# A change to a kernel

A Trainium2 kernel in raw Bass. Each change is traced through the code before it is run; then its result is given, and at the end why.

## The inputs

From the reference program:

~~~python
kernel_name = 'mk_seq_preln_d1_jaxref_r2_1cf509'
_drawn_inputs = setup_inputs
def setup_inputs(seed: int=0):
    np.random.seed(seed)
    _w = jnp.asarray
    def _L0_attn_setup():
        import jax, jax.numpy as jnp
        import numpy as np
        key = jax.random.key(seed)
        ks = jax.random.split(key, 5)
        B, S, D = (2, 1024, 512)
        scale = 0.02
        return {'x': jax.random.normal(ks[0], (B, S, D), dtype=jnp.float32), 'q_proj_weight': jax.random.normal(ks[1], (D, D), dtype=jnp.float32) * scale, 'k_proj_weight': jax.random.normal(ks[2], (D, D), dtype=jnp.float32) * scale, 'v_proj_weight': jax.random.normal(ks[3], (D, D), dtype=jnp.float32) * scale, 'o_proj_weight': jax.random.normal(ks[4], (D, D), dtype=jnp.float32) * scale}
    _L0_attn_in = _L0_attn_setup()
    def _L0_ffn_setup():
        import jax, jax.numpy as jnp
        import numpy as np
        FP8_MAX = 448.0
        def quant_fp8(x):
            amax = jnp.max(jnp.abs(x)).astype(jnp.float32)
            scale = jnp.minimum(FP8_MAX / jnp.maximum(amax, 1e-12), FP8_MAX)
            x_fp8 = jnp.clip(x * scale, -FP8_MAX, FP8_MAX).astype(jnp.float8_e4m3fn)
            return (x_fp8, 1.0 / scale)
        key = jax.random.key(seed)
        k1, k2, k3 = jax.random.split(key, 3)
        B, S, IN, OUT = (4, 4096, 512, 512)
        input = jax.random.normal(k1, (B, S, IN), dtype=jnp.float32)
        bound = 1.0 / np.sqrt(IN)
        weight = jax.random.uniform(k2, (OUT, IN), dtype=jnp.float32, minval=-bound, maxval=bound)
        bias = jax.random.uniform(k3, (OUT,), dtype=jnp.float32, minval=-bound, maxval=bound)
        return {'input': input, 'weight': weight, 'bias': bias}
    _L0_ffn_in = _L0_ffn_setup()
    _d = {'L0_attn_x': _L0_attn_in['x'], 'L0_attn_q_proj_weight': _L0_attn_in['q_proj_weight'], 'L0_attn_k_proj_weight': _L0_attn_in['k_proj_weight'], 'L0_attn_v_proj_weight': _L0_attn_in['v_proj_weight'], 'L0_attn_o_proj_weight': _L0_attn_in['o_proj_weight'], 'L0_ffn_weight': _L0_ffn_in['weight'], 'L0_ffn_bias': _L0_ffn_in['bias']}
    _x0 = _d['L0_attn_x']
    _d['L0_attn_x'] = jax.random.normal(jax.random.fold_in(jax.random.key(seed), 1), (8, 1024, 512), dtype=_x0.dtype)
    del _x0
    return _d
def setup_inputs(seed=0):
    import zlib
    import numpy as np
    out = dict(_drawn_inputs(seed))
    spreads = {}
    factors = {'L0_attn_q_proj_weight': 8.0,
     'L0_attn_k_proj_weight': 8.0,
     'L0_attn_v_proj_weight': 2.849,
     'L0_attn_o_proj_weight': 2.816,
     'L0_ffn_bias': 4.124}
    for name, (base, spread) in spreads.items():
        noise = np.random.default_rng([zlib.crc32(name.encode()), seed]).standard_normal(out[name].shape)
        drawn = base * np.exp(spread * noise) if base else spread * noise
        out[name] = jnp.asarray(drawn.astype(out[name].dtype))
    for name, factor in factors.items():
        out[name] = (out[name] * factor).astype(out[name].dtype)
    return out
~~~

## The kernel

This version passes the check below. Parts that the changes do not touch are left out, as marked.

~~~python
from contextlib import ExitStack
import concourse.bass as bass
from concourse import mybir
F32 = mybir.dt.float32
F32R = mybir.dt.float32r
BF16 = mybir.dt.bfloat16
U32 = mybir.dt.uint32
ALU = mybir.AluOpType
ACT = mybir.ActivationFunctionType
AX = mybir.AxisListType
B, S, D = 8, 1024, 512
HEADS = 16
HD = D // HEADS
P = 128
GH = P // HD
G = HEADS // GH
KC = D // P
QT = S // P
HALF = 512
TPH = HALF // P
TILES = B * QT
SCALE = HD ** -0.5
EPS = 1e-5
NEG = -3.0e38
MASKED = -1.0e30
KROWS = 3 * HD
STEPS = [(0, kt) for kt in range(TPH)] + [(1, kt) for kt in range(QT)]
NS = len(STEPS)
FIRST = (0, TPH)
LAST = (TPH - 1, NS - 1)
def first_column(s):
    qc, kt = STEPS[s]
    return max(0, kt - TPH * qc) * P
# ... lines 34 to 39 left out
MAX_UNITS = []
for half_of_q in range(2):
    for h in range(GH):
        for qt in range(half_of_q * TPH, (half_of_q + 1) * TPH):
            for kc in range(half_of_q + 1):
                last = kc == qt // TPH
# ... lines 46 to 115 stand in the diff
LAST_ITEMS, _ = counted(batch_order(False))
LAST_LN = {place: next(f for kind, g, i, f, *_ in items if (kind, i) == ("LB", QT - 1))
           for place, items in ((-1, FIRST_ITEMS), (G - 1, ITEMS))}
def build_kernel(nc, x, wq, wk, wv, wo, ffn_w, ffn_b, out):
    x_t = x.rearrange("b (t p) d -> (b t) p d", p=P)
# ... lines 121 to 126 stand in the diff
            return where.enter_context(nc.sbuf_tensor(name, shape, dt))
        def pb(where, name, shape, dt=F32):
            return where.enter_context(nc.psum_tensor(name, shape, dt))
        def sem(name):
            return ctx.enter_context(nc.semaphore(name))
        ident = sb(ctx, "ident", [P, P])
        ident_bf = sb(ctx, "ident_bf", [P, P], BF16)
# ... lines 134 to 140 stand in the diff
        w_rows = sb(mem, "w_rows", [P, 4, KC, D])
        w_high = sb(mem, "w_high", [P, 3, KC, D], F32R)
        w_low = sb(mem, "w_low", [P, 3, KC, D], F32R)
        bank = pb(mem, "w_bank", [P, 2, D])
# ... lines 145 to 149 left out
        with nc.Block() as block:
# ... lines 151 to 184 left out
            def _(act):
                for n, (w, c) in enumerate(units):
                    act.wait_ge(turned, n + 1)
                    to = w_high[:, w, c] if w < 3 else wo_T[:, c]
                    nc.scalar.activation(to, bank[:, n % 2], ACT.Copy).then_inc(high_out, 1)
            @block.vector
            def _(dve):
                for n, (w, c) in enumerate(units[:3 * KC]):
# ... lines 193 to 199 stand in the diff
        qk_part = sb(mem, "qk_part", [P, 2, 2, HALF], F32R)
        vT = sb(mem, "vT", [P, HALF])
        v_group = sb(mem, "v_group", [P, 2, QT, P])
        Qs = sb(mem, "Qs", [KROWS + 1, 2, GH, S], F32R)
        Ks = sb(mem, "Ks", [KROWS + 1, 2, GH, S], F32R)
# ... lines 205 to 226 stand in the diff
        fill_bank = pb(mem, "fill_bank", [P, 2, HALF])
        av_bank = pb(mem, "av_bank", [P, HALF])
        den_bank = pb(mem, "den_bank", [P, HALF])
        consts = sem("consts")
        ones_row = sem("ones_row")
        pool_passed, dve_passed, sp_passed = sem("pool_passed"), sem("dve_passed"), sem("sp_passed")
        scored = sem("scored")
        exp_done = sem("exp_done")
# ... lines 235 to 240 stand in the diff
        max_full = sem("max_full")
        max_free = sem("max_free")
        row_ready = sem("row_ready")
        fill_full = sem("fill_full")
        fill_free = [sem(f"fill_free{i}") for i in range(2)]
# ... lines 246 to 251 stand in the diff
        x_in_full = [sem(f"x_in_full{i}") for i in range(2)]
        bn_done = sem("bn_done")
        ln_stat_done = sem("ln_stat_done")
        eps_done = sem("eps_done")
        rstd_done = sem("rstd_done")
        x_norm_done = sem("x_norm_done")
        x_res_full = [sem(f"x_res_full{i}") for i in range(4)]
        x2_done = sem("x2_done")
# ... lines 260 to 266 stand in the diff
            return (BEFORE[0] + f) % 2, b * (PER_BATCH[0] // 2) + (BEFORE[0] + f) // 2
        def fill_count(b, f):
            return f + 1 if b is None else b * PER_BATCH[0] + (BEFORE[0] + f + 1)
        def high_count(b, h):
            return h + 1 if b is None else b * PER_BATCH[1] + (BEFORE[1] + h + 1)
        def bn_count(b, n):
            return n + 1 if b is None else b * PER_BATCH[2] + (BEFORE[2] + n + 1)
        def per_group(b, g, each, more):
            return (0 if b is None else b * (each * G)) + (each * g + more)
        def after(b, g):
# ... lines 277 to 282 stand in the diff
                body(b, ITEMS)
            body(B - 1, LAST_ITEMS)
        with nc.Block() as block:
            @block.gpsimd
            def _(pool):
# ... lines 288 to 291 left out
                nc.gpsimd.memset(mask[:], 0.0).then_inc(consts, 1)
                pool.wait_ge(consts, 1)
                nc.gpsimd.affine_select(out=mask[:], in_=mask[:], compare_op=ALU.is_ge, fill=MASKED, base=0,
                                        pattern=[[-1, P]], channel_multiplier=1).then_inc(consts, 1)
                nc.gpsimd.affine_select(out=mask_T[:], in_=mask_T[:], compare_op=ALU.is_ge, fill=MASKED, base=0,
# ... lines 297 to 313 stand in the diff
                            off = first_column(i)
                            pool.wait_ge(exp_done, per_group(b, g, GH * NS, GH * (i + 1) + 2))
                            pool.wait_ge(av_done, per_group(b, g, NS, FIRST[qc] + 1 + NS))
                            if ADDED.index(i) % (len(ADDED) // 2):
                                pool.wait_ge(added, per_group(b, g, len(ADDED), ADDED.index(i)))
                            for j in range(GH):
# ... lines 320 to 325 stand in the diff
                pe.wait_ge(consts, 3)
                pe.wait_ge(ones_row, 1)
                def fill_target(b, f):
                    bank, before = fill_no(b, f)
                    pe.wait_ge(fill_free[bank], before + 1)
                    return bank
# ... lines 332 to 351 stand in the diff
                            for t in range(TPH):
                                last = nc.tensor.transpose(fill_bank[:, bank, t * P:(t + 1) * P],
                                                           vT[:, t * P:(t + 1) * P], ident[:])
# ... lines 355 to 361 stand in the diff
                            if i == GH * TPH:
# ... lines 363 to 372 stand in the diff
                            nc.tensor.transpose(fill_bank[0:GH * QT, bank, 0:P], row_max[:],
                                                ident[:]).then_inc(fill_full, 1)
                        elif kind == "LB":
                            bank = fill_target(b, f)
                            pe.wait_ge(x_norm_done, next_batch_tiles(b, i) + 1)
                            for c in range(KC):
                                last = nc.tensor.transpose(fill_bank[:, bank, c * P:(c + 1) * P],
                                                           x_norm[:, i % 2, c * P:(c + 1) * P], ident[:])
# ... lines 381 to 387 stand in the diff
                            last.then_inc(fill_full, 1)
                        elif kind == "sc":
                            s, j = i
# ... lines 391 to 397 left out
                            last = nc.tensor.matmul(score_bank[:, j % 2, off:], Ks[:, g % 2, j, kt * P:(kt + 1) * P],
                                                    Qs[:, g % 2, j, q0 + off:q0 + HALF],
                                                    start=True, stop=not on_diagonal(s))
                            if on_diagonal(s):
                                last = nc.tensor.matmul(score_bank[:, j % 2, off:off + P], ident_bf[:], mask_T[:],
                                                        start=False, stop=True)
                            last.then_inc(scored, 1)
                        elif kind == "av":
                            qc, kt = STEPS[i]
                            off = first_column(i)
                            half_no = per_group(b, g, 2, qc)
                            if i in FIRST:
# ... lines 410 to 416 stand in the diff
                                last = nc.tensor.matmul(av_bank[rows, off:], v_group[:, g % 2, kt, rows],
                                                        tile[:, off:], start=i in FIRST, stop=i in LAST)
                            if i in DIRECT:
                                if i == LAST[1]:
                                    pe.wait_ge(added, per_group(b, g, len(ADDED), len(ADDED)))
                                    for j in range(GH):
                                        nc.tensor.matmul(den_bank[j * HD:(j + 1) * HD, :], ones[:], acc[:, 1, j],
                                                         start=False, stop=False)
                                for j in range(GH):
                                    last = nc.tensor.matmul(den_bank[j * HD:(j + 1) * HD, off:], ones[:],
# ... lines 427 to 435 stand in the diff
                                                        start=True, stop=True)
                            last.then_inc(den_done, 1)
                run(pe, work)
            @block.scalar
# ... lines 440 to 460 stand in the diff
                            gn = after(b, g)[1]
                            nc.scalar.activation(v_group[:, gn % 2, i * TPH:(i + 1) * TPH],
                                                 fill_bank[:, bank].rearrange("p (t c) -> p t c", t=TPH),
                                                 ACT.Copy).then_inc(v_done, 1)
                            act.wait_ge(v_done, per_group(*after(b, g), 2, i + 1))
                            act.sem_inc(fill_free[bank], 1)
# ... lines 467 to 471 left out
                        elif kind == "sc":
# ... lines 473 to 475 left out
                            if j == 0:
# ... lines 477 to 482 left out
                                else:
                                    k = RINGED.index(s)
                                    used = RINGED[k - 2] if k >= 2 else RINGED[k - 2] - NS
                                    act.wait_ge(av_done, per_group(b, g, NS, used + 1 + NS))
                                    if k >= 2 and used in ADDED:
                                        act.wait_ge(added, per_group(b, g, len(ADDED), ADDED.index(used) + 1))
                                    tile_of = probs[:, k % 2]
# ... lines 490 to 496 stand in the diff
                run(act, work)
# ... lines 498 to 505 stand in the diff
                nc.vector.memset(Ks[KROWS:KROWS + 1].bitcast(F32), 1.0).then_inc(ones_row, 1)
                dve.wait_ge(consts, 2)
                def low_part(b, item):
# ... lines 509 to 517 stand in the diff
                        cols = slice(i * P, (i + 1) * P)
                        nc.vector.tensor_tensor(xT[1][:, :, cols],
                                                fill_bank[:, bank].rearrange("p (c t) -> p c t", c=KC),
                                                xT[0][:, :, cols].bitcast(F32),
                                                ALU.subtract).then_inc(fill_free[bank], 1)
                    elif kind == "C":
                        dve.wait_ge(fill_full, fill_count(b, f))
# ... lines 525 to 587 stand in the diff
                            if i == 0:
                                dve.wait_ge(stats_saved, b + 1)
                            if i >= 2:
                                dve.wait_ge(x2_stat_done, b * QT + (i - 1))
                            dve.wait_ge(x_res_full[i % 4], b * 32 + 16 * (i // 4 + 1))
                            dve.wait_ge(fill_full, fill_count(b, f))
# ... lines 594 to 612 left out
            def _(sp):
                def load_x(b, i):
                    sp.sem_inc(sp_passed, 1)
                    sp.dma_start(x_in[:, i % 2], x_t[bass.ds(next_batch_tiles(b, i), 1)].rearrange(
                        "o p d -> p (o d)")).then_inc(x_in_full[i % 2], 16)
                for k in range(4):
                    sp.sem_inc(x2_stored[k], 1)
                def load_residual(b, i):
# ... lines 621 to 626 stand in the diff
                        load_x(b, 0)
                        load_x(b, 1)
# ... lines 629 to 649 stand in the diff
                        elif kind == "C":
                            gn = after(b, g)[1]
                            sp.wait_ge(fill_free[bank], before + 2)
                            for h in range(GH):
# ... lines 654 to 663 stand in the diff
                        elif kind == "sc" and g == G - 1 and i == (0, 0):
                            for k in range(4):
                                sp.wait_ge(x2_stored[k], b * 32 + 1)
                                sp.sem_inc(sp_passed, 1)
# ... lines 668 to 683 left out
def linear_block(nc, sb, pb, sem, x2_scratch, ffn_w, ffn_b, out_t, ident_bf, stats_all):
    UT = 2
    UNITS = TILES // UT
    SLOTS = 4
# ... lines 688 to 699 left out
        minus_half = sb(mem, "f_minus_half", [P, TILES])
        rstd = sb(mem, "f_rstd", [P, TILES])
        mul_col = sb(mem, "f_mul", [P, TILES])
        add_col = sb(mem, "f_add", [P, TILES])
        parts = sb(mem, "f_parts", [P, 4])
        amax = sb(mem, "f_amax", [P, 2])
        scale = sb(mem, "f_scale", [P, 2])
# ... lines 707 to 922 left out
def kernel(**inputs):
# ... lines 924 to 928 left out
    for name in _INS:
        a = _np.ascontiguousarray(inputs[name])
        arrays[f"in_{name}"] = a
        args.append(nc.dram_tensor(f"in_{name}", a.shape, mybir.dt.from_np(a.dtype), kind="ExternalInput").ap())
# ... lines 933 to 937 left out
~~~

## The check

Each version is built for the chip and then run in the instruction-level simulator with its race detector on. The run must end, and the outputs must be finite and agree with the reference within bounds. A version can fail by a data race, a semaphore race, a deadlock, NaN or inf, wrong values, a read of memory that it has not written, or a refusal by the build. The simulator fills memory that was never written with NaN and refuses most reads of bytes that still belong to an earlier tile. The race detector takes semaphore waits and drains, with what follows from them, as order. Queue order serves between TensorE's matmuls and transposes, except in the row-tile case below; on another engine it does not order a compute instruction's write after an earlier compute instruction's read, whatever the distance. It also counts as data races, when nothing orders them, two engines on one PSUM bank and 32-partition quadrant, reads included; two matmuls from different row tiles of one tiling mode into one bank and quadrant; and two Pool instructions in which different Q7 cores both read or both write the same 16 partitions, the cores being counted from each operand's start partition. A wait on an engine's compute instruction covers its earlier compute instructions. Most reads of SBUF or PSUM bytes last written under another tensor's name are refused, padding included.

## Change 1, to the kernel above

~~~diff
--- before.py
+++ after.py
@@ -46,70 +46,88 @@
                 MAX_UNITS.append((h, qt, kc, (qt - TPH * kc + 1) * P if last else HALF, last))
 NM = len(MAX_UNITS)
 PROJECTIONS = [(0, 0), (1, 0), (0, 1), (1, 1), (2, 0), (2, 1)]
-FILL = {0: "P0", 1: "P1", 2: "P2", 3: "P3 M4", 4: "M7", 5: "P4 M6", 6: "T0 M6", 7: "P5 M6",
-        8: "T1 M6", 9: "M7", 10: "M6", 11: "C0"}
-FILL_WITH_LN = {0: "P0", 1: "P1", 2: "P2", 3: "P3 M4", 4: "P4 M6", 5: "T0 P5 M5",
-                6: "LA0 LA1 T1 M6 LB0", 7: "LA2 M6 LB1", 8: "LA3 M3 LB2 LA4 M3 LB3",
-                9: "LA5 M7 LB4", 10: "LA6 M4 LB5 LA7 M4 LB6", 11: "C0 LB7"}
-def fill_items(text, done):
-    out = []
-    for word in text.split():
-        kind, n = word.rstrip("0123456789"), int(word.lstrip("PTMCLAB"))
-        if kind == "M":
-            out += [("M", done[0] + i) for i in range(n)]
-            done[0] += n
+PIECES = KC
+def spread(items, start, end):
+    return [(start + (end - start) * (n + 0.5) / len(items), item) for n, item in enumerate(items)]
+def projection(u):
+    return [("P", (u, piece)) for piece in range(PIECES)]
+def group_order(g, prepares, with_stats, with_ln):
+    placed = []
+    length = [HALF + 60 - first_column(s) for s in range(NS)]
+    at = [sum(length[:s]) / sum(length) for s in range(NS + 1)]
+    for s in range(NS):
+        for j, share in enumerate((0.0, 0.25, 0.55, 0.8)):
+            placed.append((at[s] + share * (at[s + 1] - at[s]), ("sc", g, (s, j))))
+        late = at[s] + 0.4 * (at[s + 1] - at[s])
+        if s > 0:
+            placed.append((late, ("av", g, s - 1)))
+        elif g > 0:
+            placed += [(late, ("av", g - 1, NS - 1)), (late + 1e-4, ("out", g - 1, 1)),
+                       (late + 2e-4, ("dout", g - 1, 1))]
+        if s - 1 == LAST[0]:
+            placed.append((late + 1e-4, ("out", g, 0)))
+    placed += [(at[6] + 1e-3, ("den", g, 0)), (at[6] + 1.1e-3, ("dout", g, 0))]
+    if g > 0:
+        placed += [(0.06, ("norm", g - 1, 0)), (0.14, ("norm", g - 1, 1))]
+    if g == G - 1:
+        placed.append((0.98, ("norm", g, 0)))
+    more = []
+    if with_stats:
+        more += spread([("LS", i) for i in range(QT)], 0.05, 0.90)
+    if prepares:
+        more += spread([x for u in range(4) for x in projection(u)], 0.0, Q_K_END)
+        if with_ln:
+            more.append((0.1, ("LR", 0)))
+            more += spread(projection(4), Q_K_END + 0.01, 0.36) + [(0.39, ("T", 0))]
+            more += spread(projection(5), 0.40, 0.45) + [(0.48, ("T", 1))]
+            for i in range(QT):
+                place = LN_START + LN_STEP * i
+                more += [(place, ("LA", i)), (place + 0.75 * LN_STEP, ("LB", i))]
         else:
-            out.append((kind, n))
-    return out
+            more += spread(projection(4), 0.42, 0.50) + [(0.55, ("T", 0))]
+            more += spread(projection(5), 0.60, 0.68) + [(0.73, ("T", 1))]
+        cost = [n + 70 for _, _, _, n, _ in MAX_UNITS]
+        for i in range(NM):
+            more.append((M_START + (M_END - M_START) * sum(cost[:i]) / sum(cost), ("M", i)))
+        more.append((M_END + 0.03, ("C", 0)))
+    placed += [(place, (kind, g, i)) for place, (kind, i) in more]
+    return [item for _, item in sorted(placed, key=lambda x: x[0])]
+Q_K_END = 0.30
+M_START, M_END = 0.36, 0.84
+LN_START, LN_STEP = 0.50, 0.06
 def batch_order(has_next):
     order = []
     for g in range(G):
-        prepares = has_next or g < G - 1
-        fill = (FILL_WITH_LN if g == G - 2 and has_next else FILL) if prepares else {}
-        done = [0]
-        for s in range(NS):
-            items = fill_items(fill.get(s, ""), done)
-            n = len(items)
-            part = [items[n * k // 4:n * (k + 1) // 4] for k in range(4)]
-            order += [("sc", g, (s, 0)), ("sc", g, (s, 1))]
-            order += [(k, g, i) for k, i in part[0]]
-            if s == 0 and g > 0:
-                order += [("av", g - 1, NS - 1), ("avev", g - 1, 1)]
-            if s > 0:
-                order += [("av", g, s - 1)]
-            if s - 1 == LAST[0]:
-                order += [("avev", g, 0)]
-            if s == 6:
-                order += [("den0", g, 0)]
-            order += [(k, g, i) for k, i in part[1]]
-            order += [("sc", g, (s, 2))]
-            order += [(k, g, i) for k, i in part[2]]
-            order += [("sc", g, (s, 3))]
-            order += [(k, g, i) for k, i in part[3]]
-            if s == 7:
-                order += [("norm", g, 0)]
-            if s == 1 and g > 0:
-                order += [("norm", g - 1, 1)]
-        assert not fill or done[0] == NM
-    order += [("av", G - 1, NS - 1), ("avev", G - 1, 1)]
-    order += [("O", G - 1, 0), ("O", G - 1, 1), ("norm", G - 1, 1)]
-    order += [("O", G - 1, tt) for tt in range(2, QT)] + [("stats", G - 1, 0)]
+        order += group_order(g, has_next or g < G - 1, has_next and g == G - 3, has_next and g == G - 2)
+    order += [("av", G - 1, NS - 1), ("out", G - 1, 1), ("dout", G - 1, 1)]
+    order += [("O", G - 1, 0), ("norm", G - 1, 1)]
+    order += [("O", G - 1, tt) for tt in range(1, QT)] + [("stats", G - 1, 0)]
     return order
 def first_order():
-    order = [("LA", -1, 0), ("LA", -1, 1)]
+    order = [("LS", -1, i) for i in range(QT)] + [("LR", -1, 0), ("LA", -1, 0)]
     for i in range(QT):
-        order += [("LB", -1, i)] + ([("LA", -1, i + 2)] if i + 2 < QT else [])
-    order += [("P", -1, i) for i in range(4)] + [("P", -1, 4), ("T", -1, 0), ("P", -1, 5), ("T", -1, 1)]
+        order += ([("LA", -1, i + 1)] if i + 1 < QT else []) + [("LB", -1, i)]
+    for u in range(6):
+        order += [(kind, -1, i) for kind, i in projection(u)]
+        if u >= 4:
+            order.append(("T", -1, u - 4))
     return order + [("M", -1, i) for i in range(NM)] + [("C", -1, 0)]
 F_KINDS = ("P", "T", "C", "LB", "O")
+def is_last_piece(kind, i):
+    return kind != "P" or i[1] == PIECES - 1
 def counted(order):
     f = high = bn = 0
     out = []
+    open_unit = False
     for kind, g, i in order:
+        assert not (open_unit and kind in F_KINDS and kind != "P")
         out.append((kind, g, i, f, high, bn))
-        f += kind in F_KINDS
-        high += kind == "LB" or (kind == "P" and i < 4)
-        bn += kind in ("LA", "O")
+        if kind == "P":
+            open_unit = not is_last_piece(kind, i)
+        if is_last_piece(kind, i):
+            f += kind in F_KINDS
+            high += kind == "LB" or (kind == "P" and i[0] < 4)
+            bn += kind in ("LS", "O")
     return out, (f, high, bn)
 FIRST_ITEMS, BEFORE = counted(first_order())
 ITEMS, PER_BATCH = counted(batch_order(True))
@@ -121,6 +139,7 @@
     out_t = out.rearrange("b (t p) d -> (b t) p d", p=P)
     w_scratch = nc.dram_tensor("w_scratch", (G, P, 6, KC, P), F32, kind="Internal").ap()
     x2_scratch = nc.dram_tensor("x2_scratch", (TILES, P, D), F32, kind="Internal").ap()
+    qk_scratch = nc.dram_tensor("qk_scratch", (2, 2, P, HALF), F32, kind="Internal").ap()
     ctx = ExitStack()
     with ctx:
         def sb(where, name, shape, dt=F32):
@@ -134,7 +153,7 @@
         wo_T = sb(ctx, "wo_T", [P, KC, D])
         stats_all = sb(ctx, "stats_all", [P, TILES, 4])
         weights_block(nc, sb, pb, sem, (wq, wk, wv, wo), ident, ident_bf, wo_T, w_scratch)
-        attention_block(nc, sb, pb, sem, x_t, x2_scratch, w_scratch, ident, ident_bf, wo_T, stats_all)
+        attention_block(nc, sb, pb, sem, x_t, x2_scratch, w_scratch, qk_scratch, ident, ident_bf, wo_T, stats_all)
         linear_block(nc, sb, pb, sem, x2_scratch, ffn_w, ffn_b, out_t, ident_bf, stats_all)
 def weights_block(nc, sb, pb, sem, weights, ident, ident_bf, wo_T, w_scratch):
     with ExitStack() as mem:
@@ -193,7 +212,7 @@
                     dve.wait_ge(high_out, n + 1)
                     nc.vector.tensor_tensor(w_low[:, w, c], bank[:, n % 2], w_high[:, w, c].bitcast(F32),
                                             ALU.subtract).then_inc(low_out, 1)
-def attention_block(nc, sb, pb, sem, x_t, x2_scratch, w_scratch, ident, ident_bf, wo_T, stats_all):
+def attention_block(nc, sb, pb, sem, x_t, x2_scratch, w_scratch, qk_scratch, ident, ident_bf, wo_T, stats_all):
     with ExitStack() as mem:
         xT = [sb(mem, f"xT_{part}", [P, KC, S], F32R) for part in ("high", "low")]
         w_group = sb(mem, "w_group", [P, 6, KC, P], F32R)
@@ -205,22 +224,21 @@
         probs = sb(mem, "probs", [P, 2, GH, HALF])
         acc = sb(mem, "acc", [P, 2, GH, HALF])
         attn_T = sb(mem, "attn_T", [P, G, S])
-        rec = sb(mem, "rec", [P, HALF])
+        den = sb(mem, "den", [P, 2, HALF])
         x_in = sb(mem, "x_in", [P, 2, D])
         x_norm = sb(mem, "x_norm", [P, 2, D])
         x_res = sb(mem, "x_res", [P, 4, D])
         ones = sb(mem, "ones", [P, HD])
-        mask = sb(mem, "mask", [P, P])
+        mask = sb(mem, "mask", [P, P], BF16)
         mask_T = sb(mem, "mask_T", [P, P], BF16)
-        masked = sb(mem, "masked", [P, 2, P])
-        maxima = sb(mem, "maxima", [P, 3, GH * QT])
+        maxima = sb(mem, "maxima", [P, 2, GH * QT])
         row_max = sb(mem, "row_max", [P, GH * QT])
         neg_max = sb(mem, "neg_max", [GH * QT, P], F32R)
         bn = sb(mem, "bn", [P, 2, 6])
-        ln_stat = sb(mem, "ln_stat", [P, 2, 2])
-        var_eps = sb(mem, "var_eps", [P, 1])
-        rstd = sb(mem, "rstd", [P, 2])
-        minus_half = sb(mem, "minus_half", [P, 1])
+        ln_stat = sb(mem, "ln_stat", [P, QT, 2])
+        var_eps = sb(mem, "var_eps", [P, QT])
+        rstd = sb(mem, "rstd", [P, QT])
+        minus_half = sb(mem, "minus_half", [P, QT])
         x2_stat = sb(mem, "x2_stat", [P, QT, 4])
         score_bank = pb(mem, "score_bank", [P, 2, HALF])
         max_bank = pb(mem, "max_bank", [P, 2, HALF])
@@ -235,6 +253,7 @@
         added = sem("added")
         av_done = sem("av_done")
         den_done = sem("den_done")
+        den_out = sem("den_out")
         rec_done = sem("rec_done")
         av_out = sem("av_out")
         normed = sem("normed")
@@ -246,6 +265,7 @@
         high_done = sem("high_done")
         vT_done = sem("vT_done")
         v_done = sem("v_done")
+        parked = [sem(f"parked{i}") for i in range(2)]
         stacked = [sem(f"stacked{i}") for i in range(2)]
         rows_in = sem("rows_in")
         w_in = sem("w_in")
@@ -260,7 +280,7 @@
         x2_stat_done = sem("x2_stat_done")
         stats_saved = sem("stats_saved")
         x2_stored = [sem(f"x2_stored{i}") for i in range(4)]
-        UNIT_DMAS = 16 * 3 * GH
+        UNIT_DMAS = 16 * 3
         def fill_no(b, f):
             if b is None:
                 return f % 2, f // 2
@@ -277,6 +297,8 @@
             return (0, 0) if b is None else (b, g + 1)
         def next_batch_tiles(b, i):
             return i if b is None else b * QT + (QT + i)
+        def x_in_count(b, n):
+            return (0 if b is None else (b + 1) * (16 * QT)) + 16 * (n // 2 + 1)
         def run(eng, body):
             body(None, FIRST_ITEMS)
             with eng.Fori(0, B - 1) as b:
@@ -297,17 +319,18 @@
                                         pattern=[[1, P]], channel_multiplier=-1).then_inc(consts, 1)
                 def work(b, items):
                     for kind, g, i, f, high, bnn in items:
-                        if kind == "LA":
-                            n = next_batch_tiles(b, i)
-                            if not (b is None and i == 0):
-                                pool.wait_ge(rstd_done, n)
-                            pool.wait_ge(ln_stat_done, n + 1)
+                        if kind == "LR":
+                            n = next_batch_tiles(b, 0)
+                            if b is not None:
+                                pool.wait_ge(rstd_done, b + 1)
+                                pool.wait_ge(x_norm_done, n)
+                            pool.wait_ge(ln_stat_done, n + QT)
                             pool.sem_inc(pool_passed, 1)
-                            nc.gpsimd.tensor_scalar(var_eps[:], ln_stat[:, i % 2, 1:2], EPS, None,
+                            nc.gpsimd.tensor_scalar(var_eps[:], ln_stat[:, :, 1], EPS, None,
                                                     ALU.add).then_inc(eps_done, 1)
-                            pool.wait_ge(eps_done, n + 1)
+                            pool.wait_ge(eps_done, 1 if b is None else b + 2)
                             pool.sem_inc(pool_passed, 1)
-                            nc.gpsimd.tensor_tensor(rstd[:, i % 2:i % 2 + 1], var_eps[:], minus_half[:],
+                            nc.gpsimd.tensor_tensor(rstd[:], var_eps[:], minus_half[:],
                                                     ALU.pow).then_inc(rstd_done, 1)
                         elif kind == "av" and i in ADDED:
                             qc = STEPS[i][0]
@@ -320,6 +343,11 @@
                                 last = nc.gpsimd.tensor_tensor(acc[:, qc, j, off:], acc[:, qc, j, off:],
                                                                probs[:, RINGED.index(i) % 2, j, off:], ALU.add)
                             last.then_inc(added, 1)
+                        elif kind == "norm":
+                            pool.wait_ge(rec_done, per_group(b, g, 2, i + 1 + 2))
+                            pool.wait_ge(av_out, per_group(b, g, 2, i + 2))
+                            part = attn_T[:, g, i * HALF:(i + 1) * HALF]
+                            nc.gpsimd.tensor_tensor(part, part, den[:, i], ALU.mult).then_inc(normed, 1)
                 run(pool, work)
             @block.tensor
             def _(pe):
@@ -332,20 +360,21 @@
                 def work(b, items):
                     for kind, g, i, f, high, bnn in items:
                         if kind == "P":
-                            w, half = PROJECTIONS[i]
-                            if i == 0:
+                            unit, c = i
+                            w, half = PROJECTIONS[unit]
+                            if i == (0, 0):
                                 pe.wait_ge(w_in, per_group(*after(b, g), 16, 16))
                                 if g in (-1, G - 1):
                                     ln_bank, before = fill_no(b, LAST_LN[g])
                                     pe.wait_ge(fill_free[ln_bank], before + 2)
-                            bank = fill_target(b, f)
+                            bank = fill_target(b, f) if c == 0 else fill_no(b, f)[0]
                             cols = slice(half * HALF, (half + 1) * HALF)
-                            for c in range(KC):
-                                for wp, xp in ((0, 0), (1, 0), (0, 1)):
-                                    last = nc.tensor.matmul(fill_bank[:, bank], w_group[:, 2 * w + wp, c],
-                                                            xT[xp][:, c, cols], start=(c == 0 and wp + xp == 0),
-                                                            stop=(c == KC - 1 and xp == 1))
-                            last.then_inc(fill_full, 1)
+                            for wp, xp in ((0, 0), (1, 0), (0, 1)):
+                                last = nc.tensor.matmul(fill_bank[:, bank], w_group[:, 2 * w + wp, c],
+                                                        xT[xp][:, c, cols], start=(c == 0 and wp + xp == 0),
+                                                        stop=(c == KC - 1 and xp == 1))
+                            if is_last_piece(kind, i):
+                                last.then_inc(fill_full, 1)
                         elif kind == "T":
                             bank = fill_target(b, f)
                             pe.wait_ge(vT_done, per_group(*after(b, g), 2, i + 1))
@@ -355,7 +384,7 @@
                             last.then_inc(fill_full, 1)
                         elif kind == "M":
                             bn_, gn = after(b, g)
-                            h, qt, kc, n, _ = MAX_UNITS[i]
+                            h, qt, kc, n, diagonal = MAX_UNITS[i]
                             if i == 0:
                                 for slot in range(2):
                                     pe.wait_ge(stacked[slot], per_group(bn_, gn, 2 * UNIT_DMAS, UNIT_DMAS))
@@ -363,10 +392,14 @@
                                 for slot in range(2):
                                     pe.wait_ge(stacked[slot], per_group(bn_, gn, 2 * UNIT_DMAS, 2 * UNIT_DMAS))
                             pe.wait_ge(max_free, per_group(bn_, gn, NM, i + 1))
-                            nc.tensor.matmul(max_bank[:, i % 2, 0:n],
-                                             Qs[0:KROWS, gn % 2, h, qt * P:(qt + 1) * P],
-                                             Ks[0:KROWS, gn % 2, h, kc * HALF:kc * HALF + n],
-                                             start=True, stop=True).then_inc(max_full, 1)
+                            last = nc.tensor.matmul(max_bank[:, i % 2, 0:n],
+                                                    Qs[0:KROWS, gn % 2, h, qt * P:(qt + 1) * P],
+                                                    Ks[0:KROWS, gn % 2, h, kc * HALF:kc * HALF + n],
+                                                    start=True, stop=not diagonal)
+                            if diagonal:
+                                last = nc.tensor.matmul(max_bank[:, i % 2, n - P:n], ident_bf[:], mask[:],
+                                                        start=False, stop=True)
+                            last.then_inc(max_full, 1)
                         elif kind == "C":
                             bank = fill_target(b, f)
                             pe.wait_ge(row_ready, per_group(*after(b, g), 1, 1))
@@ -381,7 +414,7 @@
                             last.then_inc(fill_full, 1)
                         elif kind == "O":
                             bank = fill_target(b, f)
-                            pe.wait_ge(normed, b * (2 * G) + (2 * G + i // TPH))
+                            pe.wait_ge(normed, b * (2 * G) + (2 * G + 1 + i // TPH))
                             for c in range(G):
                                 last = nc.tensor.matmul(fill_bank[:, bank], attn_T[:, c, i * P:(i + 1) * P],
                                                         wo_T[:, c], start=(c == 0), stop=(c == G - 1))
@@ -410,7 +443,7 @@
                                 pe.wait_ge(av_out, half_no + 1)
                             pe.wait_ge(exp_done, per_group(b, g, GH * NS, GH * (i + 1) + 2))
                             if i == DIRECT[0]:
-                                pe.wait_ge(rec_done, half_no + 1)
+                                pe.wait_ge(den_out, half_no + 1)
                             for j in range(GH):
                                 tile = acc[:, qc, j] if i in FIRST else probs[:, RINGED.index(i) % 2, j]
                                 rows = slice(j * HD, (j + 1) * HD)
@@ -427,9 +460,8 @@
                                                             probs[:, RINGED.index(i) % 2, j, off:],
                                                             start=i == DIRECT[0], stop=i == LAST[1])
                             last.then_inc(av_done, 1)
-                        elif kind == "den0":
-                            half_no = per_group(b, g, 2, 0)
-                            pe.wait_ge(rec_done, half_no + 1)
+                        elif kind == "den":
+                            pe.wait_ge(den_out, per_group(b, g, 2, 1))
                             pe.wait_ge(added, per_group(b, g, len(ADDED), TPH - 1))
                             for j in range(GH):
                                 last = nc.tensor.matmul(den_bank[j * HD:(j + 1) * HD, :], ones[:], acc[:, 0, j],
@@ -440,21 +472,23 @@
             def _(act):
                 act.sem_inc(exp_done, 2)
                 act.sem_inc(av_out, 1)
+                act.sem_inc(den_out, 1)
                 def work(b, items):
                     for kind, g, i, f, high, bnn in items:
                         if kind in F_KINDS:
                             bank, before = fill_no(b, f)
-                        if kind == "P":
+                        if kind == "P" and is_last_piece(kind, i):
                             act.wait_ge(fill_full, fill_count(b, f))
-                            if i < 4:
-                                bn_, gn = after(b, g)
-                                if not (g < 0 and i < 2):
-                                    act.wait_ge(stacked[i % 2], per_group(bn_, gn, 2 * UNIT_DMAS, i // 2 * UNIT_DMAS))
-                                nc.scalar.activation(qk_part[:, i % 2, 0], fill_bank[:, bank],
+                            unit = i[0]
+                            bn_, gn = after(b, g)
+                            if unit < 4:
+                                if not (g < 0 and unit < 2):
+                                    act.wait_ge(parked[unit % 2], per_group(bn_, gn, 2 * 16, unit // 2 * 16))
+                                nc.scalar.activation(qk_part[:, unit % 2, 0], fill_bank[:, bank],
                                                      ACT.Copy).then_inc(high_done, 1)
                             else:
                                 nc.scalar.activation(vT[:], fill_bank[:, bank], ACT.Copy).then_inc(vT_done, 1)
-                                act.wait_ge(vT_done, per_group(*after(b, g), 2, i - 4 + 1))
+                                act.wait_ge(vT_done, per_group(bn_, gn, 2, unit - 4 + 1))
                                 act.sem_inc(fill_free[bank], 1)
                         elif kind == "T":
                             act.wait_ge(fill_full, fill_count(b, f))
@@ -490,7 +524,14 @@
                             act.wait_ge(scored, per_group(b, g, GH * NS, GH * s + j + 1))
                             nc.scalar.activation(tile_of[:, j, off:], score_bank[:, j % 2, off:], ACT.Exp,
                                                  scale=SCALE).then_inc(exp_done, 1)
-                        elif kind == "avev":
+                        elif kind == "dout":
+                            if i == 0:
+                                act.wait_ge(den_done, per_group(b, g, 1, 2))
+                            else:
+                                act.wait_ge(av_done, per_group(b, g, NS, NS + NS))
+                            act.wait_ge(normed, per_group(b, g, 2, i + 1))
+                            nc.scalar.activation(den[:, i], den_bank[:], ACT.Copy).then_inc(den_out, 1)
+                        elif kind == "out":
                             act.wait_ge(av_done, per_group(b, g, NS, LAST[i] + 1 + NS))
                             nc.scalar.activation(attn_T[:, g, i * HALF:(i + 1) * HALF], av_bank[:],
                                                  ACT.Copy).then_inc(av_out, 1)
@@ -498,8 +539,8 @@
             @block.vector
             def _(dve):
                 dve.sem_inc(max_free, 2)
-                dve.sem_inc(rec_done, 1)
-                dve.sem_inc(normed, 1)
+                dve.sem_inc(rec_done, 2)
+                dve.sem_inc(normed, 2)
                 dve.sem_inc(stats_saved, 1)
                 dve.sem_inc(fill_free[0], 1)
                 dve.sem_inc(fill_free[1], 1)
@@ -509,9 +550,10 @@
                     kind, g, i, f, high, bnn = item
                     bank, before = fill_no(b, f)
                     if kind == "P":
+                        slot = i[0] % 2
                         dve.wait_ge(high_done, high_count(b, high))
-                        nc.vector.tensor_tensor(qk_part[:, i % 2, 1], fill_bank[:, bank],
-                                                qk_part[:, i % 2, 0].bitcast(F32),
+                        nc.vector.tensor_tensor(qk_part[:, slot, 1], fill_bank[:, bank],
+                                                qk_part[:, slot, 0].bitcast(F32),
                                                 ALU.subtract).then_inc(fill_free[bank], 1)
                     elif kind == "LB":
                         dve.wait_ge(high_done, high_count(b, high))
@@ -525,63 +567,49 @@
                         nc.vector.tensor_scalar(neg_max[:], fill_bank[0:GH * QT, bank, 0:P], -1.0, None,
                                                 ALU.mult).then_inc(fill_free[bank], 1)
                 def work(b, items):
+                    transposed_in = {}
                     waiting = []
                     for item in items:
                         kind, g, i, f, high, bnn = item
-                        if waiting and (kind in F_KINDS or kind == "sc"):
+                        if waiting and (kind in F_KINDS or kind in ("sc", "av", "norm")):
                             low_part(b, waiting.pop())
-                        if kind == "LA":
-                            n = next_batch_tiles(b, i)
-                            dve.wait_ge(x_in_full[i % 2], (0 if b is None else (b + 1) * (8 * QT)) + 16 * (i // 2 + 1))
-                            if not (b is None and i < 2):
-                                dve.wait_ge(x_norm_done, n - 1)
+                        if kind == "LS":
+                            dve.wait_ge(x_in_full[i % 2], x_in_count(b, i))
+                            if i >= 2:
+                                dve.wait_ge(ln_stat_done, next_batch_tiles(b, i) - 1)
                             nc.vector.bn_stats(bn[:, i % 2], x_in[:, i % 2]).then_inc(bn_done, 1)
                             dve.wait_ge(bn_done, bn_count(b, bnn))
                             dve.sem_inc(dve_passed, 1)
-                            nc.vector.bn_aggr(ln_stat[:, i % 2], bn[:, i % 2]).then_inc(ln_stat_done, 1)
+                            nc.vector.bn_aggr(ln_stat[:, i], bn[:, i % 2]).then_inc(ln_stat_done, 1)
+                        elif kind == "LA":
+                            if i == 0:
+                                dve.wait_ge(rstd_done, 1 if b is None else b + 2)
+                            if i >= 2:
+                                dve.wait_ge(fill_full, fill_count(b, transposed_in[i - 2]))
+                            dve.wait_ge(x_in_full[i % 2], x_in_count(b, QT + i))
+                            nc.vector.tensor_scalar(x_norm[:, i % 2], x_in[:, i % 2], ln_stat[:, i, 0:1],
+                                                    rstd[:, i:i + 1], ALU.subtract,
+                                                    ALU.mult).then_inc(x_norm_done, 1)
                         elif kind == "LB":
-                            n = next_batch_tiles(b, i)
-                            dve.wait_ge(rstd_done, n + 1)
-                            nc.vector.tensor_scalar(x_norm[:, i % 2], x_in[:, i % 2], ln_stat[:, i % 2, 0:1],
-                                                    rstd[:, i % 2:i % 2 + 1], ALU.subtract,
-                                                    ALU.mult).then_inc(x_norm_done, 1)
+                            transposed_in[i] = f
                             waiting.append(item)
-                        elif kind == "P" and i < 4:
+                        elif kind == "P" and is_last_piece(kind, i) and i[0] < 4:
                             waiting.append(item)
                         elif kind == "M":
                             bn_, gn = after(b, g)
-                            h, qt, kc, n, last = MAX_UNITS[i]
-                            full = n - P if last else n
+                            h, qt, kc, n, _ = MAX_UNITS[i]
                             col = h * QT + qt
-                            if last:
-                                dve.wait_ge(max_free, per_group(bn_, gn, NM, i - 1 + 2))
                             dve.wait_ge(max_full, per_group(bn_, gn, NM, i + 1))
-                            if full:
-                                ins = nc.vector.tensor_reduce(maxima[:, kc, col:col + 1], max_bank[:, i % 2, 0:full],
-                                                              AX.X, ALU.max)
-                            elif last:
-                                dve.sem_inc(dve_passed, 1)
-                            if last:
-                                ins = nc.vector.tensor_tensor_reduce(
-                                    out=masked[:, i % 2], in0=max_bank[:, i % 2, full:n], in1=mask[:], scale=1.0, scalar=NEG,
-                                    op0=ALU.add, op1=ALU.max, accum_out=maxima[:, 2, col:col + 1])
-                            ins.then_inc(max_free, 1)
+                            nc.vector.tensor_reduce(maxima[:, kc, col:col + 1], max_bank[:, i % 2, 0:n],
+                                                    AX.X, ALU.max).then_inc(max_free, 1)
                         elif kind == "C":
                             dve.wait_ge(max_free, per_group(*after(b, g), NM, NM + 2))
                             nc.vector.tensor_reduce(row_max[:], maxima[:].rearrange("p a n -> p n a"), AX.X,
                                                     ALU.max).then_inc(row_ready, 1)
                             waiting.append(item)
                         elif kind == "norm":
-                            if i == 0:
-                                dve.wait_ge(den_done, per_group(b, g, 1, 2))
-                            else:
-                                dve.wait_ge(av_done, per_group(b, g, NS, NS + NS))
-                            dve.wait_ge(normed, per_group(b, g, 2, i + 1))
-                            nc.vector.reciprocal(rec[:], den_bank[:]).then_inc(rec_done, 1)
-                            dve.wait_ge(rec_done, per_group(b, g, 2, i + 2))
-                            dve.wait_ge(av_out, per_group(b, g, 2, i + 2))
-                            part = attn_T[:, g, i * HALF:(i + 1) * HALF]
-                            nc.vector.tensor_tensor(part, part, rec[:], ALU.mult).then_inc(normed, 1)
+                            dve.wait_ge(den_out, per_group(b, g, 2, i + 2))
+                            nc.vector.reciprocal(den[:, i], den[:, i]).then_inc(rec_done, 1)
                         elif kind == "O":
                             bank, before = fill_no(b, f)
                             x2 = x_res[:, i % 4]
@@ -621,6 +649,15 @@
                     sp.sem_inc(sp_passed, 1)
                     sp.dma_start(x_res[:, i % 4], x_t[bass.ds(b * QT + i, 1)].rearrange(
                         "o p d -> p (o d)")).then_inc(x_res_full[i % 4], 16)
+                def stack_unit(group, unit):
+                    bn_, gn = group
+                    w, half = PROJECTIONS[unit]
+                    sp.wait_ge(parked[unit % 2], per_group(bn_, gn, 2 * 16, (unit // 2 + 1) * 16))
+                    for n, part in enumerate(((0, 1, 0), (0, 0, 1))[w]):
+                        sp.dma_start((Qs, Ks)[w][n * HD:(n + 1) * HD, gn % 2, :,
+                                                 half * HALF:(half + 1) * HALF].bitcast(F32),
+                                     qk_scratch[unit % 2, part].rearrange("(h c) t -> c h t", h=GH)
+                                     ).then_inc(stacked[unit % 2], 16)
                 def work(b, items):
                     if b is None:
                         sp.dma_start(w_group[:].bitcast(F32), w_scratch[0]).then_inc(w_in, 16)
@@ -629,21 +666,18 @@
                     for kind, g, i, f, high, bnn in items:
                         if kind in F_KINDS:
                             bank, before = fill_no(b, f)
-                        if kind == "P" and i < 4:
-                            gn = after(b, g)[1]
-                            w, half = PROJECTIONS[i]
-                            if g >= 0 and i == 0:
+                        if kind == "P" and is_last_piece(kind, i) and i[0] < 4:
+                            unit = i[0]
+                            if g >= 0 and unit == 0:
                                 sp.wait_ge(scored, per_group(b, g, GH * NS, 1))
                             sp.wait_ge(fill_free[bank], before + 2)
-                            stack = (Qs, Ks)[w]
-                            parts = ((0, 1, 0), (0, 0, 1))[w]
-                            for n, part in enumerate(parts):
-                                for h in range(GH):
-                                    sp.dma_start(stack[n * HD:(n + 1) * HD, gn % 2, h,
-                                                       half * HALF:(half + 1) * HALF].bitcast(F32),
-                                                 qk_part[h * HD:(h + 1) * HD, i % 2, part].bitcast(F32)
-                                                 ).then_inc(stacked[i % 2], 16)
-                        elif kind == "P" and i == 5:
+                            sp.dma_start(qk_scratch[unit % 2].rearrange("a p t -> p a t"),
+                                         qk_part[:, unit % 2].bitcast(F32)).then_inc(parked[unit % 2], 16)
+                            if unit > 0:
+                                stack_unit(after(b, g), unit - 1)
+                            if unit == 3:
+                                stack_unit(after(b, g), unit)
+                        elif kind == "P" and i == (5, PIECES - 1):
                             sp.wait_ge(fill_full, fill_count(b, f))
                             if b is None or not (isinstance(b, int) and b == B - 1 and g == G - 2):
                                 sp.dma_start(w_group[:].bitcast(F32), w_scratch[(g + 2) % G]).then_inc(w_in, 16)
@@ -654,10 +688,13 @@
                                 sp.dma_start(
                                     Qs[KROWS:KROWS + 1, gn % 2, h, :].bitcast(F32).rearrange("p (t q) -> p t q", t=QT),
                                     neg_max[h * QT:(h + 1) * QT, :].bitcast(F32)).then_inc(rows_in, 16)
-                        elif kind == "LB" and i + 2 < QT:
+                        elif kind == "LS":
+                            sp.wait_ge(bn_done, bn_count(b, bnn))
+                            load_x(b, (i + 2) % QT)
+                        elif kind == "LA" and i + 2 < QT:
                             sp.wait_ge(x_norm_done, next_batch_tiles(b, i) + 1)
                             load_x(b, i + 2)
-                        elif kind == "sc" and g == G - 2 and i == (0, 0) and items is ITEMS:
+                        elif kind == "sc" and g == 0 and i == (0, 0) and items is ITEMS:
                             sp.wait_ge(x_norm_done, b * QT + QT)
                             load_x(b, 0)
                             load_x(b, 1)
~~~

### Trace

**Step 1. Hunks in order.**
- Schedule: `FILL` tables go. `group_order` places items by fractions, P is split into `KC` pieces, and LS, LR, LA and LB separate the norm. `counted` advances on last pieces.
- `qk_scratch` DRAM tensor (2, 2, P, HALF) is added and passed down.
- SBUF: `rec` becomes `den` [P,2,HALF], `mask` is BF16, `masked` goes, `maxima` has 2 planes, and the ln tiles are widened to QT.
- Semaphores `den_out` and `parked[2]` are added. `UNIT_DMAS` becomes 48.
- Pool: LR does all eight rstd values, and norm multiplies `attn_T` by `den`.
- PE: piecewise P, mask matmul into `max_bank`, O waits one higher, and den waits on `den_out`.
- ACT: P waits on `parked`, no longer on `stacked`. `dout` copies `den_bank`.
- DVE: LS and LA are split, M has one reduce, and norm is a reciprocal on `den`.
- SP: Q/K parts go to `qk_scratch`, then `stack_unit` reads them. x is loaded twice per tile.

**Step 2. Do the fill counts survive the pieces?** `counted` advances f only at the last piece, and PE increments `fill_full` only there. Per batch there are 24 P, 8 T, 4 C, 8 LB and 8 O, which is 52 and even, so `PER_BATCH[0] // 2` is exact. Before the loop there are 8+6+2+1 = 17. In the LN group, P ends before 0.45, T1 is at 0.48 and LB0 at 0.545, so no other F item falls inside a unit. PE targets the bank at `c == 0` only, with `before + 1`. The counts hold.

**Step 3. x loads.** Each batch loads 2 at the start, 8 from LS and 6 from LA, 16 in all, or 8 per slot and 128 in the semaphore. `x_in_count` uses `(b + 1) * (16 * QT)` = 128(b+1). LS 6 loads tile 0 into slot 0 after `bn_done` of LS 6. LA 0 then waits 16*(8//2+1) = 80, the fifth load of slot 0. Loads 0, 2, 4, 6, 0 are five. It agrees.

**Step 4. LN statistics.** For b=0, LR waits `x_norm_done` 8, `ln_stat_done` 16 and `rstd_done` 1, then `eps_done` 2. DVE waits `rstd_done` 2. LS i rewrites `ln_stat[:, i]`, which the previous LA i read on the same engine. PE's LB waits `x_norm_done`, ACT's high part follows, and DVE's `dve.wait_ge(high_done, ...)` closes that order. `x_norm` slot reuse is closed by `fill_count(b, transposed_in[i - 2])`.

**Step 5. Maxima.** M unit i waits `max_free` i+1, and the initial 2 plus i-1 reductions give that. For a diagonal unit the first matmul has `start=True` over n columns, and the mask matmul adds with `start=False` to the last P of them. `mask[q,k]` keeps q-k >= 0, the right triangle for rows q. PE has waited `consts` 3. C's read of `maxima` is ordered before the next group's writes, since low_part C waits for PE's transpose, which waited `row_ready`. Plane 1 for qt < 4 is not written by M. Its initial fill is in a left-out line.

**Step 6. Denominator.** `den_out` starts at 1. den (g,0) waits 2g+1, reached by dout (g-1,1). DIRECT[0] of the second half waits 2g+2, reached by dout (g,0). dout (g,i) waits `normed` 2g+i+1. With the initial 2 this is norm (g-1,i), the last reader of `den[:, i]`. Pool waits `rec_done` 2g+i+3, met by that half's reciprocal. O 0 waits 8b+9, which is 2+8b+7, norm (3,0). The chain closes, and GpSimd now reads `den` in SBUF, not PSUM.

**Step 7. Is `qk_part` protected?** At unit 2 ACT waits `parked[0]` >= base+16, the park of unit 0. DVE's low part waits for ACT's high part. So both planes are rewritten only after the park DMA has read them. `stack_unit` waits `parked` at 16 or 32 before reading the scratch, so the read after write in DRAM is ordered as well.

**Step 8. Is `qk_scratch` protected against rewriting?** The first trip on SP, with b None and group 0:
- Unit 0: park writes `qk_scratch[0]`.
- Unit 1: park writes `qk_scratch[1]`, then `stack_unit(..., 0)` waits `parked[0]` 16 and issues three DMAs reading `qk_scratch[0]`, each with `then_inc(stacked[unit % 2], 16)`.
- Unit 2: `sp.wait_ge(fill_free[bank], before + 2)`, then `sp.dma_start(qk_scratch[unit % 2]...)` writes `qk_scratch[0]` again.

Something must say that the three reads are complete. The `fill_free` wait comes from DVE's low part of unit 2, behind ACT's high part, behind `parked[0]` 16 and PE's matmuls. None of these waits on `stacked`. The former `act.wait_ge(stacked[i % 2], ...)` was the only such wait between units, and it became `parked`. PE first waits on `stacked` at M 0, which stands after all P units in `first_order`. In later groups M begins at 0.36 against `Q_K_END` 0.30.

**Step 9. Could the shared SP queue give that order?** The Trainium skill's DMA page says a later descriptor's completion implies earlier reads only within one queue of one SDMA engine, and that nothing orders DMAs across the 16 engines. The park's slowest dimension is 128 and the stack's is 32 (`c h t`), so both spread over 16 engines with different splits. The same DRAM rows are therefore read by one engine and rewritten by another without order. Unit 3's park over the scratch read by `stack_unit(1)` has the same gap. Unit 0 of the next group is covered by SP's wait on `scored`, behind PE's `stacked` waits.

**Step 10. The `stacked` count itself.** M 0 waits `stacked[0]` >= 48. Unit 2's stack DMAs are three more of 16 each. PE's M wait stands after the scratch rewrite of unit 2.

**Step 11. Operands of the new DMAs.** The destination `[n*HD:(n+1)*HD, gn % 2, :, half]` is 32x4x512 and the source viewed `c h t` is 32x4x512. The partition is dim 0 on the SBUF side. Legal.

**Step 12. Weighing.** The counts for fill, x, statistics and denominator close. The unordered DRAM write over `qk_scratch[unit % 2]` exists from the first preparation on every schedule, since no semaphore connects it to the stacking reads. The forecast is a data race in DRAM at the park of unit 2.

Verdict before the run: it fails with a data race (chance of passing: 8 in 100).

### Result

The version failed with a data race.

~~~text
RaceCondition: Single-core race (core 0)
WRITE(qk_scratch) without proper synchronization with prior op READ(qk_scratch) that updates stacked0 to 48, but this WRITE only waited on stacked0 >= 0. Both are SDMA packets (numbered per (queue, engine) ring, over the whole run, in the order their producers registered them): prior is packets on HWDGE queue of SP (qSPDynamicHW) engines 0,1,2,3,4,5,6,7,8,9,10,11,12,13,14,15 (#49 on engine 0); current is packets on HWDGE queue of SP (qSPDynamicHW) engines 0,1,2,3,4,5,6,7,8,9,10,11,12,13,14,15 (#50 on engine 0): the two DMAs spray these bytes over their engines differently (or the simulator doe [cut]
Prior Instruction I-12346 :  SP DMACopy out=[dt.float32@Qs_set+524288:[[8192, 32], [1024, 4], [1, 512]]] in=[dt.float32@qk_scratch_set:[[512, 32], [16384, 4], [1, 512]]] queue=qSPDynamicHW mode=Copy oob_is_err=True cce_op=AluOpType.bypass single_packet=False ant_dge_precooked=True  update:S[stacked0]+=16
Current Instruction I-12348 :  SP DMACopy wait:S[fill_free0]>=7 out=[dt.float32@qk_scratch_set:[[512, 128], [65536, 2], [1, 512]]] in=[dt.float32@qk_part_set:[[2048, 128], [512, 2], [1, 512]]] queue=qSPDynamicHW mode=Copy oob_is_err=True cce_op=AluOpType.bypass single_packet=False ant_dge_precooked=True  update:S[parked0]+=16
~~~

## Trying a fix

Step 8 found this fault: I-12348 is unit 2's park into `qk_scratch`, holding only `fill_free0` >= 7, and I-12346 is unit 0's third stacking read, which brings `stacked0` to 48. The park must wait for that count; unit 3 needs `stacked[1]` likewise.

~~~diff
--- before.py
+++ after.py
@@ -672,4 +672,7 @@
                                 sp.wait_ge(scored, per_group(b, g, GH * NS, 1))
                             sp.wait_ge(fill_free[bank], before + 2)
+                            if unit >= 2:
+                                sp.wait_ge(stacked[unit % 2],
+                                           per_group(*after(b, g), 2 * UNIT_DMAS, UNIT_DMAS))
                             sp.dma_start(qk_scratch[unit % 2].rearrange("a p t -> p a t"),
                                          qk_part[:, unit % 2].bitcast(F32)).then_inc(parked[unit % 2], 16)
~~~

Units 0 and 1 are stacked before the parks of units 2 and 3 on SP, so each wait for 48 above the group's base can be met. Units 0 and 1 of the next group stay behind `scored`. No space is added. The remaining risk is a fault elsewhere in this wide change, likely in left-out lines, since the run stopped early. Chance of passing: 82 in 100.

The patched version passed the check.

The run confirms that the two waits on `stacked` remove the reported race and that no second fault shows in the simulator; the patched version was not run on a chip. The patch cures the fault and keeps the change whole. It gives up the overlap of the parks of units 2 and 3 with the stacking reads of units 0 and 1: SP's queue stands at each wait. The change's other hunks passed together, and none was tested alone.

## Why change 1 failed

The deciding rule is the Trainium skill's, on its DMA page: nothing orders DMAs across the 16 engines, so the completion semaphore of the reads has to be waited for. Before the change `qk_scratch` did not exist, and `act.wait_ge(stacked[i % 2], ...)` held back the rewriting of `qk_part`, which the stacking DMAs then read directly. A chip is exposed too: `Qs` could receive unit 2's Q values, those of the other half, in place of unit 0's.

The trace in hindsight. The verdict before the run was right. Steps 8 and 9 decided it and hold: they named the pair and the missing `stacked` wait. Step 5 rests on a left-out line for the initial fill of `maxima`. In the patched version SP issues unit 2's park, and so its stacking DMAs, only after `stacked[0]` has reached 48 above the group's base. Those increments come after the ones that PE's wait at M 0 counts; the same holds for `stacked[1]`. No chip run was made.

To carry over. When a change routes data through a reused DRAM slot and swaps the wait on the final DMA for a wait on the first hop, check that each rewrite of the slot is ordered after the completion of the DMAs that read it, by a wait on their semaphore or through another wait that follows from one, as units 0 and 1 of the next group are through `scored`. One issuing queue does not give that order where the DMAs spread the same bytes over different engines.
